# A change to a kernel

A Trainium2 kernel in Tile for eight cores. Each change is traced through the code before it is run; then its result is given, and at the end why.

## The inputs

From the reference program:

~~~python
kernel_name = 'mk_vit_tower_postln_d1_tok_img768_r4_76e0e3'
~~~

The reference program's inputs, by name, type and shape, before any split over the cores:

~~~text
x: bfloat16 [64, 3, 112, 112]
L0_tok_W: bfloat16 [192, 768]
L0_attn_w_attn: bfloat16 [192, 576]
L0_attn_b_attn: bfloat16 [576]
L0_attn_w_proj: bfloat16 [192, 192]
L0_attn_b_proj: bfloat16 [192]
L0_attn_rel_emb: bfloat16 [511, 16]
L0_ffn_Wg: bfloat16 [8, 192]
L0_ffn_bg: bfloat16 [8]
L0_ffn_Wqkv: bfloat16 [576, 192]
L0_ffn_bqkv: bfloat16 [576]
L0_ffn_Wproj: bfloat16 [192, 192]
L0_ffn_bproj: bfloat16 [192]
L0_ffn_A: bfloat16 [8, 16, 192]
L0_ffn_ba: bfloat16 [8, 16]
L0_ffn_Bm: bfloat16 [8, 576, 16]
L0_ffn_bb: bfloat16 [8, 576]
~~~

## The kernel

This version passes the check below.

~~~python
import numpy as np
import ml_dtypes
import concourse.bass as bass
import concourse.tile as tile
from concourse import mybir
from concourse.libnrt import PhysicalAddress, get_dma_mask_from_physical, logical_to_physical_core_id
BF = mybir.dt.bfloat16
F16 = mybir.dt.float16
F32 = mybir.dt.float32
ACTF = mybir.ActivationFunctionType
ALU = mybir.AluOpType
AX = mybir.AxisListType
T = 49
NP = 4
W = 64
NT = 8 * W
BIG = -1.0e30
ORDER = """
WM7 XR00 XR01 XP00 XP01 XE002 XE001 WT0 XE010 XE000 WT1 XR11 XE012 ED02 XE011 XR10 WE1:A XP11 WE0:D XP10 XE111
ED10 EM0 XE101 XE110 XE100 XE112 XE102 EM1 EE0:D EL0 QD000 Q00 EE1:A KW QD010 Q01 EL1 Qk00:A KX Qw00:A QD020
Qd00:D Q02 Qv01:A Qv00:A Qk01:D Qp00:P SA00 Qw02:A Qw01:D PC Qv02:A Qd01:D KY Qk02:D SB00 Qp01:D TM000 PCf:A
Sn00 PA Qp02:P QD030 Q03 PCe:D Sd00 Qd02:P SA01 Qv03:A PAe:D TT00 Qk03:D Qw03:D SB01 E00 Te00 Qp03:D PB Qd03:D
Sn01 Y00 PBe:A TM010 PD Sd01 Yl00 SA02 Yx00 PDe0:A SB02 Yy00 TT01 Sn02 PDe1:A Z00 Sd02 SA03 Te01 Zs00 SB03 E01
Zm00 Sn03 Y01 Zl00 TM020 Zx00 Yl01 TT02 Zh00 Yx01 Sd03 UD00 U0 Te02 E02 Yy01 Uh0:D Z01 Ul0 Y02 UD11 Zs01 Yl02
G0 Zm01 TM031 Yx02 Ga0 Zl01 Gb0 TT03 Zx01 Yy02 Gx0 Zh01 Z02 Gk0 Te03 Gr0 U1 Gw0 E03 Zs02 Uh1:A Gz0 Y03 Ul1 H0
Yl03 Zm02 G1 Hb0:D Yx03 Ha0:D Zl02 Ga1 Yy03 UD22 Zx02 Gb1 Zh02 Gx1 Z03 Gk1 U2 Gr1 Zs03 UD31 Uh2:A Gw1 Zm03 Gz1
Zl03 Ul2 H1 Zx03 Zh03 G2 Hb1:A Ha1:A Ga2 U3 Gb2 QD101 Uh3:A Q10 Gx2 Ul3 Gk2 G3 Gr2 Qk10:A QD111 Gw2 Ga3 Qv10:A
Q11 Gz2 Qd10:P Qw10:A Gb3 Qp10:D Gx3 H2 Gk3 Qk11:A Gr3 SA10 Gw3 Hb2:A Qp11:P Qd11:D Ha2:A TM100 SB10 Qv11:A Gz3
QD120 Q12 Qw11:A Sn10 H3 Qk12:A Sd10 SA11 Hb3:A SB11 Qd12:D Qp12:P Ha3:A TT10 Qw12:A Sn11 Qv12:A QD130 Q13 Te10
Sd11 SA12 Qk13:A TM110 SB12 TT11 Qv13:A Qd13:D Qw13:A Sn12 E11 Te11 E10 Y10 Qp13:D SA13 Sd12 Yl10 TM120 Y11
Yx10 SB13 TT12 Yl11 Yy10 Yx11 Sn13 Z10 Te12 E12 Yy11 Sd13 Y12 TM130 Z11 Zs10 Yl12 TT13 Zm10 Yx12 Zs11 Zl10 Yy12
Zx10 E13 Zm11 Te13 Zh10 O0 Z12 Zl11 Zs12 Y13 Zx11 Zm12 Zh11 O1 Yl13 Zl12 Yx13 Zx12 Yy13 Zh12 O2 Z13 Zs13 Zm13
Zl13 Zx13 Zh13 O3
"""
def input_shard_spec():
    return {"x": (("core_a", "core_b", "hbm"), None, None, None)}
def _consts():
    p = np.arange(128)
    ident = np.eye(128, dtype=np.float32)
    half = p // 64
    tok = p % 64
    ok = tok < T
    obd = ((half[:, None] == half[None, :]) & ok[:, None] & ok[None, :]).astype(np.float32)
    c = np.arange(32)
    obd32 = ((half[:, None] == (c // 16)[None, :]) & ok[:, None]).astype(np.float32)
    j = np.arange(T)
    i2 = ((tok[:, None] == j[None, :])).astype(np.float32)
    mask_s = np.where(j[None, :] > np.minimum(tok, T - 1)[:, None], BIG, 0.0).astype(np.float32)
    mask_t = np.where((tok[:, None] > j[None, :]) & ok[:, None], BIG, 0.0).astype(np.float32)
    slot_img = (p // 16) % 2
    sel = np.stack([(slot_img == 0), (slot_img == 1)], 1).astype(np.float32)
    mv4 = np.stack([((p // 16) % 4 == v) for v in range(4)], 1).astype(np.float32)
    parts = [("ident", ident), ("mv4", mv4), ("i2", i2), ("mask_s", mask_s), ("mask_t", mask_t), ("obd", obd),
             ("obd32", obd32), ("sel", sel)]
    offs, o = {}, 0
    for n, a in parts:
        offs[n] = (o, a.shape[1])
        o += a.shape[1]
    o += o % 2
    blob = np.zeros((128, o), np.float32)
    for n, a in parts:
        blob[:, offs[n][0]:offs[n][0] + a.shape[1]] = a
    return blob.astype(ml_dtypes.bfloat16), offs
def _ap(t, dims, offset=0):
    a = t
    return bass.AP(tensor=a.tensor, offset=a.offset + offset, ap=[list(a.ap[0])] + [list(d) for d in dims])
def kernel(tc: tile.TileContext, ins: dict, outs: list) -> None:
    nc = tc.nc
    out = outs[0]
    PE, ACT, DVE, POOL = nc.tensor, nc.scalar, nc.vector, nc.gpsimd
    blob, offs = _consts()
    cdram = nc.inline_tensor(blob, name="kconst")
    def cp(eng, o, i):
        if eng is ACT:
            ACT.copy(out=o, in_=i)
        else:
            eng.tensor_copy(out=o, in_=i)
    import contextlib
    with contextlib.ExitStack() as es:
        es.enter_context(nc.allow_low_precision("16-bit matmul operands"))
        wp = es.enter_context(tc.tile_pool(name="w", bufs=1))
        sb = es.enter_context(tc.tile_pool(name="sb", bufs=4))
        ps = es.enter_context(tc.tile_pool(name="ps", bufs=1, space=bass.MemoryType.PSUM))
        def bank(name):
            return ps.tile([128, 512], F32, tag="mm", bufs=4, name=name)
        def two(tag, name, dt=F32):
            return ps.tile([128, 2, 512 if dt is F32 else 1024], dt, tag=tag, name=name)
        ACT.preload_act_table_set("natural_log_exp_and_others")
        xs = wp.tile([84, 2, 1792], BF, name="xs")
        xv = ins["x"][:, :, :, :].flatten().rearrange("(h p f) -> p h f", h=2, p=84)
        ws = wp.tile([96, 2, 768], BF, name="ws")
        cs = wp.tile([128, blob.shape[1] - 128], BF, name="cs")
        idt = wp.tile([128, 128], BF, name="idt")
        wa = wp.tile([97, 2, 576], BF, name="wa")
        wa1 = wp.tile([97, 2, 2, 64], BF, name="wa1")
        rel = wp.tile([128, 16, 16], BF, name="rel")
        eb = [wp.tile([97, 192], BF, name=f"eb{a}") for a in range(2)]
        wqx = wp.tile([64, 9, 224], BF, name="wqx")
        las = wp.tile([128, 192], BF, name="las")
        wgs = wp.tile([8, 192], BF, name="wgs")
        bmx = wp.tile([64, 8, 9, 16], BF, name="bmx")
        bmr = wp.tile([64, 9, 96], BF, name="bmr")
        wq2 = wp.tile([128, 2, 576], BF, name="wq2")
        wg2 = wp.tile([97, 2, 136], BF, name="wg2")
        bm2 = wp.tile([104, 576], BF, name="bm2")
        wps = wp.tile([96, 2, 192], BF, name="wps")
        rv = ins["L0_attn_rel_emb"][0:T - 1, :]
        bmv = ins["L0_ffn_Bm"][:, :, :]
        SP = nc.sync
        zz = wp.tile([128, 512], BF, name="zz")
        wpj = [wp.tile([128, 2, 3, 192], BF, name=f"wpj{a}") for a in range(2)]
        DVE.memset(zz[:], 0.0)
        POOL.memset(rel[:], 0.0)
        POOL.memset(wpj[0][:], 0.0)
        SP.dma_start(out=xs[:, 0, :], in_=xv[:, 0, :])
        nc.scalar.dma_start(out=idt[:], in_=cdram[:, 0:128])
        SP.dma_start(out=ws[:], in_=ins["L0_tok_W"][:, :].rearrange("(c p) d -> p c d", p=96))
        nc.scalar.dma_start(out=xs[:, 1, :], in_=xv[:, 1, :])
        SP.dma_start(out=wa[0:96, :, :], in_=ins["L0_attn_w_attn"][:, :].rearrange("(c p) o -> p c o", p=96))
        nc.scalar.dma_start(out=wa[96:97, 0, :], in_=ins["L0_attn_b_attn"][:].unsqueeze(0))
        SP.dma_start(out=cs[:], in_=cdram[:, 128:])
        SP.dma_start(out=rel[1:T, 4:16, :],
                     in_=bass.AP(tensor=rv.tensor, offset=rv.offset, ap=[[16, T - 1], [0, 12], [1, 16]]))
        SP.dma_start(out=eb[0][96:97, :], in_=ins["L0_attn_b_proj"][:].unsqueeze(0))
        SP.dma_start(out=wqx[:, :, 0:192], in_=ins["L0_ffn_Wqkv"][:, :].rearrange("(k p) c -> p k c", p=64))
        SP.dma_start(out=las[:], in_=ins["L0_ffn_A"][:, :, :].rearrange("e r c -> (e r) c"))
        SP.dma_start(out=wgs[:], in_=ins["L0_ffn_Wg"][:, :])
        SP.dma_start(out=bmx[:].rearrange("p e k r -> p (e k) r"),
                     in_=bass.AP(tensor=bmv.tensor, offset=bmv.offset, ap=[[16, 64], [1024, 72], [1, 16]]))
        for v in range(4):
            for ii in range(2):
                r = 32 * v + 16 * ii
                SP.dma_start(out=wpj[0][r:r + 16, ii, :, :],
                             in_=ins["L0_attn_w_proj"][:, :].rearrange("(g p) c -> p g c", p=64)[16 * v:16 * v + 16, :, :])
        SP.dma_start(out=wps[:], in_=ins["L0_ffn_Wproj"][:, :].rearrange("(k p) c -> p k c", p=96))
        SP.dma_start(out=wg2[96:97, 0, 0:8], in_=ins["L0_ffn_bg"][:].unsqueeze(0))
        SP.dma_start(out=wg2[96:97, 0, 8:136], in_=ins["L0_ffn_ba"][:, :].rearrange("e r -> (e r)").unsqueeze(0))
        bq = ins["L0_ffn_bqkv"][:]
        bb = ins["L0_ffn_bb"][:, :]
        for rows, dst, src, n in ((1, wq2[96:97, 0, :], bq, 0), (8, bm2[96:104, :], bb, 576)):
            for c0, o0, step, wd in ((0, 0, 192, 128), (256, 128, 192, 64)):
                SP.dma_start(out=dst[:, c0:c0 + 2 * wd].rearrange("p (a b) -> p a b", a=2),
                             in_=bass.AP(tensor=src.tensor, offset=src.offset + o0,
                                         ap=[[n or 576, rows], [step, 2], [1, wd]]))
            SP.dma_start(out=dst[:, 384:576],
                         in_=bass.AP(tensor=src.tensor, offset=src.offset + 384, ap=[[n or 576, rows], [1, 192]]))
        SP.dma_start(out=eb[1][96:97, :], in_=ins["L0_ffn_bproj"][:].unsqueeze(0))
        def C(n, rows=128):
            o, w = offs[n]
            return cs[0:rows, o - 128:o - 128 + w]
        hT = [wp.tile([128, 2, NT], F16, name=f"hT{a}") for a in range(2)]
        hlo = [wp.tile([96, 2, NT], F16, name=f"hlo{a}") for a in range(2)]
        hwT = wp.tile([104, NT], F16, name="hwT")
        qq = [wp.tile([128, 2, 4, 2 * W], F16, name=f"qq{p}") for p in range(NP)]
        vb = [wp.tile([128, 12, 32], F16, name=f"vb{p}") for p in range(NP)]
        yT = [wp.tile([128, 168], F16, name=f"yT{p}") for p in range(NP)]
        eps = wp.tile([128, 1], F32, name="eps")
        idf = wp.tile([128, 128], F32, name="idf")
        id16 = wp.tile([128, 128], F16, name="id16")
        wT = wp.tile([128, 6, 192], BF, name="wT")
        xT = wp.tile([128, 2, 2, 3, 4 * W], BF, name="xT")
        wpp = wp.tile([96, 24, 2, 16], BF, name="wpp")
        otile = wp.tile([128, NP, 192], BF, name="otile")
        mx = wp.tile([128, 4, 2, T], F16, name="mx")
        i2x = wp.tile([128, T, 12], BF, name="i2x")
        sel32 = wp.tile([128, 2], F32, name="sel32")
        p64 = lambda v: v.rearrange("p (n t) -> p n t", t=W)[:, :, T:W]
        for p in range(NP):
            DVE.memset(vb[p][:], 0.0)
        DVE.memset(hT[0][96:97, 0, :], 1.0)
        POOL.memset(p64(hlo[0][:].rearrange("p c t -> p (c t)")), 0.0)
        POOL.memset(p64(hT[0][0:96, :, :].rearrange("p c t -> p (c t)")), 0.0)
        for p in range(NP):
            POOL.memset(p64(qq[p][:].rearrange("p g v t -> p (g v t)")), 0.0)
            POOL.memset(yT[p][:, 147:168], 0.0)
        POOL.memset(eps[:], 1e-5)
        POOL.tensor_copy(out=wa1[0:96, :, :, :],
                         in_=wa[0:96, :, 0:384].rearrange("p c (a b) -> p c a b", a=2)[:, :, :, 128:192])
        POOL.tensor_copy(out=wa1[96:97, 0, :, :],
                         in_=wa[96:97, 0, 0:384].rearrange("p (a b) -> p a b", a=2)[:, :, 128:192])
        POOL.tensor_copy(out=mx[:], in_=C("mv4").unsqueeze(2).unsqueeze(3).broadcast_to([128, 4, 2, T]))
        POOL.tensor_copy(out=i2x[:], in_=C("i2").unsqueeze(2).broadcast_to([128, T, 12]))
        POOL.tensor_copy(out=sel32[:], in_=C("sel"))
        POOL.tensor_copy(out=idf[:], in_=idt[:])
        POOL.tensor_copy(out=id16[:], in_=idt[:])
        POOL.memset(hT[1][96:97, 0, :], 1.0)
        for t in eb:
            POOL.memset(t[0:96, 96:192], 0.0)
            POOL.tensor_copy(out=t[0:96, 0:96], in_=idt[0:96, 0:96])
        def KW():
            POOL.tensor_copy(out=wqx[:, :, 192:224].rearrange("p k (e r) -> p k e r", e=2),
                             in_=bmx[:, 0:2, :, :].rearrange("p e k r -> p k e r"))
        def KX():
            POOL.tensor_copy(out=bmr[:].rearrange("p k (e r) -> p k e r", e=6),
                             in_=bmx[:, 2:8, :, :].rearrange("p e k r -> p k e r"))
        def KY():
            POOL.tensor_copy(out=wpp[:], in_=wps[:].rearrange("p k c -> p (k c)").rearrange(
                "p (n d) -> p n d", d=16).unsqueeze(2).broadcast_to([96, 24, 2, 16]))
        def toks(v, i0, n):
            return v[:, i0 * W:(i0 + n) * W].rearrange("p (i t) -> p i t", i=n)[:, :, 0:T]
        def sl(p):
            return slice(2 * p * W, (2 * p + 2) * W)
        def mm(o, lhsT, rhs, start=False, stop=False):
            PE.matmul(o, lhsT=lhsT, rhs=rhs, start=start, stop=stop, skip_group_check=True)
        def mk(n, dt=F32):
            return ps.tile([128, 512 if dt is F32 else 1024], dt, tag="mm", bufs=4, name=n)
        live = {}
        def WM(n):
            w_ps = mk("warm")
            for i in range(n):
                mm(w_ps[:], zz[:, 0:128], zz[:], True, True)
        def DU():
            WM(1)
        def XR(h, q):
            xr = live["xr", h, q] = sb.tile([84, 7, 8, 16], BF, name="xr")
            cp((DVE, ACT)[q], xr[:], xs[:, h, q * 896:q * 896 + 896].rearrange("p (y w z) -> p w y z", y=8, w=7))
        def XP(h, q):
            xr = live["xr", h, q]
            x_ps = live["x", h, q] = two(("S", "ST")[q], "xps", BF)[:, 0, :] if h else mk("xps", BF)[:]
            for w in range(7):
                PE.transpose(x_ps[:, w * 84:w * 84 + 84], xr[:, w, :, :].rearrange("p y z -> p (y z)"), idt[0:84, 0:84])
        def XE(h, q, c):
            src = _ap(live["x", h, q], [[21, 4], [1, 7], [84, 7]], offset=c * 7)
            dst = xT[:, h, q, c, :].rearrange("p (b t) -> p b t", t=W)[:, :, 0:T].rearrange("p b (y x) -> p b y x", y=7)
            cp((ACT, DVE)[q], dst, src)
        def WT(u):
            wt_ps = live["w", u] = mk("wtps", BF)[:, 0:576].rearrange("p (k c) -> p k c", k=3)
            for k in range(3):
                for c in range(2):
                    kk = u * 3 + k
                    PE.transpose(wt_ps[:, k, c * 96:(c + 1) * 96], ws[:, c, kk * 128:(kk + 1) * 128], idt[0:96, 0:96])
        def WE(u, eng):
            cp(eng, wT[:, u * 3:u * 3 + 3, :], live["w", u])
        def fill(t, n):
            for i in range(n):
                mm(t[:], zz[:, 0:128], zz[:], True, True)
        def ED(h, n):
            fill(live.setdefault(("h", h), mk("hps")), n)
        def EM(h):
            h_ps = live["h", h]
            for m in range(2):
                n = 0
                for c in range(3):
                    for q in range(2):
                        mm(h_ps[0:96, m * 196:m * 196 + 196], wT[:, c * 2 + q, m * 96:(m + 1) * 96],
                           toks(xT[:, h, q, c, :], 0, 4), n == 0 and m == 0, n == 5)
                        n += 1
        def hview(t, h):
            return t[0:96, :, 4 * h * W:4 * (h + 1) * W].rearrange("p c (i t) -> p c i t", t=W)[:, :, :, 0:T]
        def EE(h, eng):
            cp(eng, hview(hT[0], h), live["h", h][0:96, 0:392].rearrange("p (c i t) -> p c i t", c=2, t=T))
        def EL(h):
            DVE.tensor_tensor(out=hview(hlo[0], h), in0=live["h", h][0:96, 0:392].rearrange("p (c i t) -> p c i t", c=2, t=T),
                              in1=hview(hT[0], h), op=ALU.subtract)
        qdst = {0: 0, 1: 64, 3: 128, 4: 192, 2: 256, 5: 320, 6: 384, 7: 448, 8: 512}
        def PA():
            t_ps = live["pa"] = mk("wqps", BF)
            for k in range(9):
                PE.transpose(t_ps[0:96, qdst[k]:qdst[k] + 64], wqx[:, k, 0:96], idt[0:64, 0:64])
        def PAe(eng):
            cp(eng, wq2[0:96, 0, :], live["pa"][0:96, 0:576])
        def PB():
            t_ps = live["pb"] = mk("wqps", BF)
            for k in range(9):
                PE.transpose(t_ps[:, qdst[k]:qdst[k] + 64], wqx[:, k, 96:224], idt[0:64, 0:64])
        def PBe(eng):
            cp(eng, wq2[:, 1, :], live["pb"][:, 0:576])
        def PC():
            t_ps = live["pc"] = mk("bmps", BF)
            for k in range(9):
                PE.transpose(t_ps[0:96, qdst[k]:qdst[k] + 64], bmr[:, k, :], idt[0:64, 0:64])
            g = t_ps[0:96, 576:848].rearrange("p (c o) -> p c o", c=2)
            for c in range(2):
                PE.transpose(g[:, c, 8:136], las[:, c * 96:(c + 1) * 96], idt[:])
            for c in range(2):
                PE.transpose(g[:, c, 0:8], wgs[:, c * 96:(c + 1) * 96], idt[0:8, 0:8])
        def PCe(eng):
            cp(eng, wg2[0:96, :, :], live["pc"][0:96, 576:848].rearrange("p (c o) -> p c o", c=2))
        def PCf(eng):
            cp(eng, bm2[0:96, :], live["pc"][0:96, 0:576])
        def PD():
            t_ps = live["pd"] = mk("wpps", BF)
            for g in range(3):
                for k in range(2):
                    PE.transpose(t_ps[:, g * 192 + k * 96:g * 192 + (k + 1) * 96],
                                 wpp[:, k * 12 + g * 4:k * 12 + g * 4 + 4, :, :].rearrange("p n i d -> p (n i d)"),
                                 idt[0:96, 0:96])
        def PDe(ii, eng):
            src = live["pd"][:, 0:576].rearrange("p (g c) -> p g c", g=3)
            if eng is ACT:
                ACT.activation(out=wpj[1][:, ii, :, :], in_=src, func=ACTF.Copy, scale=sel32[:, ii:ii + 1])
            else:
                DVE.tensor_scalar(out=wpj[1][:, ii, :, :], in0=src, scalar1=sel32[:, ii:ii + 1], scalar2=None,
                                  op0=ALU.mult)
        qks, pts, h2s, tgs, dds, yzs = {}, {}, {}, {}, {}, {}
        def Q(a, p):
            h = hT[a]
            m_ps = live["q", p]
            t0 = toks(h[0:97, 0, :], 2 * p, 2)
            t1 = toks(h[0:(128 if a else 96), 1, :], 2 * p, 2)
            for u in range(3):
                o = m_ps[:, u * 2 * T:(u + 1) * 2 * T]
                if a:
                    mm(o, wq2[0:97, 0, u * 128:u * 128 + 128], t0, u == 0)
                    mm(o, wq2[:, 1, u * 128:u * 128 + 128], t1)
                    mm(o, bm2[:, u * 128:u * 128 + 128], toks(hwT[:], 2 * p, 2), False, True)
                else:
                    w0 = wa1[0:97, 0, :, :].rearrange("p a b -> p (a b)") if u == 2 else wa[0:97, 0, u * 192:u * 192 + 128]
                    w1 = wa1[0:96, 1, :, :].rearrange("p a b -> p (a b)") if u == 2 else wa[0:96, 1, u * 192:u * 192 + 128]
                    mm(o, w0, t0, u == 0)
                    mm(o, w1, t1, False, u == 0)
                    if u:
                        mm(o, rel[:].rearrange("p s d -> p (s d)")[:, (64 if u == 1 else 0):(192 if u == 1 else 128)],
                           idt[:, 0:T].unsqueeze(1).broadcast_to([128, 2, T]), False, True)
            v_ps = m_ps[:, 6 * T:6 * T + 192]
            if a:
                mm(v_ps, h[0:97, 0, sl(p)], wq2[0:97, 0, 384:576])
                mm(v_ps, h[:, 1, sl(p)], wq2[:, 1, 384:576])
                mm(v_ps, hwT[:, sl(p)], bm2[:, 384:576], False, True)
            else:
                mm(v_ps, h[0:97, 0, sl(p)], wa[0:97, 0, 384:576])
                mm(v_ps, h[0:96, 1, sl(p)], wa[0:96, 1, 384:576], False, True)
        def QD(a, p, n):
            live["q", p] = mk("qkv")
            fill(live["q", p], n)
        def Qk(a, p, eng):
            qk = qks[a, p] = sb.tile([128, 3, 2, T], F16, name="qk")
            cp(eng, qk[:], live["q", p][:, 0:6 * T].rearrange("p (u i t) -> p u i t", u=3, t=T))
        def Qm(eng, a, p, g, r):
            o = qq[p][128 - r:128, g, :, :].rearrange("p v (i t) -> p v i t", t=W)[:, :, :, 0:T]
            eng.tensor_tensor(out=o, in0=qks[a, p][0:r, 2 * g, :, :].unsqueeze(1).broadcast_to([r, 4, 2, T]),
                              in1=mx[0:r, :, :, :], op=ALU.mult)
        def Qd(a, p, eng):
            Qm(eng, a, p, 0, 128)
        def Qp(a, p, eng):
            Qm(eng, a, p, 1, 64)
        def Qv(a, p, eng):
            cp(eng, vb[p][0:T, :, 0:16], live["q", p][0:T, 6 * T:6 * T + 192].rearrange("p (h d) -> p h d", d=16))
        def Qw(a, p, eng):
            cp(eng, vb[p][64:64 + T, :, 16:32],
               live["q", p][64:64 + T, 6 * T:6 * T + 192].rearrange("p (h d) -> p h d", d=16))
        groups = ((64, 0, 0, 1), (64, 1, 1, 2), (0, 0, 2, 0))
        def blk(t, pos):
            b, c = pos // 2, (pos % 2) * 256
            return t[:, b, c:c + 196]
        def all3(t):
            return _ap(t[:, 0, :], [[256, 3], [1, 196]])
        def causal(t, name):
            for r0, pos in ((64, 0), (0, 2), (64, 1)):
                for ii in range(2):
                    r = slice(r0, r0 + 64)
                    mm(blk(t, pos)[64 * ii:64 * ii + 64, :], idt[r, r],
                       C(name)[r, :].unsqueeze(1).broadcast_to([64, 4, T]), pos != 1)
        def kof(a, p, r0, g, ii):
            return qks[a, p][r0:r0 + 64, 1 + g, ii, :]
        def SA(a, p):
            s_ps = live["s"] = two("S", "s_ps")
            if a == 0:
                causal(s_ps, "mask_s")
            heads(a, p, (groups[0], groups[2]))
        def SB(a, p):
            heads(a, p, (groups[1],))
        def heads(a, p, gs):
            s_ps = live["s"]
            for v in range(4):
                for r0, g, pos, grp in gs:
                    for ii in range(2):
                        mm(blk(s_ps, pos)[64 * ii:64 * ii + 64, v * T:v * T + T],
                           qq[p][r0:r0 + 64, g, v, ii * W:ii * W + W], kof(a, p, r0, g, ii),
                           a == 1 and v == 0 and pos != 1, True)
        def Sn(a, p):
            nm = live["nm", p] = sb.tile([128, 12], BF, name="nm")
            DVE.tensor_reduce(out=nm[:].rearrange("p (g v) -> p g v", g=3),
                              in_=all3(live["s"]).rearrange("p g (v j) -> p g v j", v=4),
                              axis=AX.X, op=ALU.max, negate=True)
        def Sd(a, p):
            nm = live["nm", p]
            dd = dds[a, p] = sb.tile([128, T, 12], BF, name="dd")
            DVE.tensor_tensor(out=dd[:], in0=i2x[:], in1=nm[:].unsqueeze(1).broadcast_to([128, T, 12]), op=ALU.mult)
        def TM(a, p, nd):
            t_ps = live["t"] = two("ST", "t_ps")
            for i in range(nd):
                mm(t_ps[:, 1, 256:512], zz[:, 0:128], zz[:, 0:256], True, True)
            if a == 0:
                causal(t_ps, "mask_t")
        def TT(a, p):
            t_ps = live["t"]
            for pos in (0, 1, 2):
                mm(blk(t_ps, pos), C("obd"), dds[a, p][:, :, pos * 4:pos * 4 + 4].rearrange("p i h -> p h i"),
                   a == 1 and pos != 1)
            for gs in ((groups[0], groups[2]), (groups[1],)):
                for r0, g, pos, grp in gs:
                    for ii in range(2):
                        mm(blk(t_ps, pos)[64 * ii:64 * ii + T, :], kof(a, p, r0, g, ii),
                           qq[p][r0:r0 + 64, g, :, ii * W:ii * W + T], False, True)
        def Te(a, p):
            t_ps = live["t"]
            pt = pts[a, p] = sb.tile([128, 3, 4, T], F16, name="pt")
            ACT.activation(out=pt[:].rearrange("p g v i -> p g (v i)"), in_=all3(t_ps), func=ACTF.Exp, scale=0.25)
        def E(a, p):
            yz = yzs[a, p] = mk("yz")
            z_ps = yz[:, 294:486]
            mm(z_ps, hT[a][0:97, 0, sl(p)], eb[a][:], True)
            mm(z_ps[:, 96:192], hT[a][0:96, 1, sl(p)], idt[0:96, 0:96])
            if a == 0:
                for c in range(2):
                    mm(z_ps[:, c * 96:c * 96 + 96], hlo[0][:, c, sl(p)], idt[0:96, 0:96])
        def Y(a, p):
            pt, y_ps = pts[a, p], yzs[a, p][:, 0:294]
            for r0, g, pos, grp in groups:
                for v in range(4):
                    mm(y_ps[32 * v:32 * v + 32, pos * T:pos * T + T], vb[p][:, 4 * grp + v, :], pt[:, pos, v, :],
                       False, True)
            for v in range(4):
                mm(y_ps[32 * v:32 * v + 32, 147:294], C("obd32"), pt[:, :, v, :], False, True)
        def Yl(a, p):
            rs = live["rs", p] = sb.tile([128, 147], F32, name="rs")
            ACT.activation(out=rs[:], in_=yzs[a, p][:, 147:294], func=ACTF.Ln)
        def Yx(a, p):
            rs = live["rs", p]
            ACT.activation(out=rs[:], in_=rs[:], func=ACTF.Exp, scale=-1.0)
        def Yy(a, p):
            DVE.tensor_tensor(out=yT[p][:, 0:147], in0=yzs[a, p][:, 0:147], in1=live["rs", p][:], op=ALU.mult)
        def Z(a, p):
            z_ps = yzs[a, p][:, 294:486]
            for r0, g, pos, grp in groups:
                for ii in range(2):
                    mm(z_ps[64 * ii:64 * ii + 64, :], yT[p][:, pos * T:pos * T + 64], wpj[a][:, ii, grp, :],
                       False, pos == 2)
        def Zs(a, p):
            st6 = live["st6", p] = sb.tile([128, 6], F32, name="st6")
            DVE.bn_stats(out=st6[:], in_=yzs[a, p][:, 294:486])
        def Zm(a, p):
            mv = live["mv", p] = sb.tile([128, 2], F32, name="mv")
            DVE.bn_aggr(out=mv[:], in_=live["st6", p][:])
        def Zl(a, p):
            rstd = live["rstd", p] = sb.tile([128, 1], F32, name="rstd")
            ACT.activation(out=rstd[:], in_=live["mv", p][:, 1:2], func=ACTF.Ln, bias=eps[:], scale=1.0)
        def Zx(a, p):
            rstd = live["rstd", p]
            ACT.activation(out=rstd[:], in_=rstd[:], func=ACTF.Exp, scale=-0.5)
        def Zh(a, p):
            z_ps, mv, rstd = yzs[a, p][:, 294:486], live["mv", p], live["rstd", p]
            if a == 0:
                h2 = h2s[p] = sb.tile([128, 192], F32, name="h2")
                ho = h2[:]
            else:
                ho = otile[:, p, :]
            DVE.tensor_scalar(out=ho, in0=z_ps, scalar1=mv[:, 0:1], scalar2=rstd[:], op0=ALU.subtract, op1=ALU.mult)
        def UD(p, n):
            tgs[p] = mk("tg")
            fill(tgs[p], n)
        def U(p):
            tg = tgs[p]
            x_ps = tg[0:96, 0:256].rearrange("p (c t) -> p c t", c=2)
            for c in range(2):
                PE.transpose(x_ps[:, c, :], h2s[p][:, c * 96:(c + 1) * 96], idf[:])
        def Uh(p, eng):
            cp(eng, hT[1][0:96, :, sl(p)], tgs[p][0:96, 0:256].rearrange("p (c t) -> p c t", c=2))
        def Ul(p):
            DVE.tensor_tensor(out=hlo[1][:, :, sl(p)], in0=tgs[p][0:96, 0:256].rearrange("p (c t) -> p c t", c=2),
                              in1=hT[1][0:96, :, sl(p)], op=ALU.subtract)
        def G(p):
            h = hT[1]
            g_ps = tgs[p][:, 256:392]
            mm(g_ps, h[0:97, 0, sl(p)], wg2[0:97, 0, :], True)
            mm(g_ps, h[0:96, 1, sl(p)], wg2[0:96, 1, :])
            for c in range(2):
                mm(g_ps[:, 0:8], hlo[1][:, c, sl(p)], wg2[0:96, c, 0:8], False, c == 1)
        def Ga(p):
            m8 = live["m8", p] = sb.tile([128, 8], F32, name="m8")
            DVE.max(out=m8[:], in_=tgs[p][:, 256:264])
        def Gb(p):
            lm = live["lm", p] = sb.tile([128, 8], F32, name="lm")
            DVE.tensor_scalar(out=lm[:], in0=tgs[p][:, 256:264], scalar1=live["m8", p][:, 0:1], scalar2=None,
                              op0=ALU.subtract)
        def Gx(p):
            ex = live["ex", p] = sb.tile([128, 8], F32, name="ex")
            sm = live["sm", p] = sb.tile([128, 1], F32, name="sm")
            ACT.activation(out=ex[:], in_=live["lm", p][:], func=ACTF.Exp, accum_out=sm[:])
        def Gr(p):
            ri = live["ri", p] = sb.tile([128, 1], F32, name="ri")
            DVE.reciprocal(out=ri[:], in_=live["sm", p][:])
        def Gk(p):
            mk_ = live["mk", p] = sb.tile([128, 8], F32, name="mk")
            DVE.scalar_tensor_tensor(out=mk_[:], in0=tgs[p][:, 256:264], scalar=live["m8", p][:, 1:2],
                                     in1=live["ex", p][:], op0=ALU.is_ge, op1=ALU.mult)
        def Gw(p):
            hw = dds["hw", p] = sb.tile([128, 136], F16, name="hw")
            DVE.tensor_scalar(out=hw[:, 128:136], in0=live["mk", p][:], scalar1=live["ri", p][:], scalar2=2.0,
                              op0=ALU.mult, op1=ALU.mult)
        def Gz(p):
            hw = dds["hw", p]
            DVE.tensor_tensor(out=hw[:, 0:128].rearrange("p (e r) -> p e r", r=16),
                              in0=tgs[p][:, 264:392].rearrange("p (e r) -> p e r", r=16),
                              in1=hw[:, 128:136].unsqueeze(2).broadcast_to([128, 8, 16]), op=ALU.mult)
        def H(p):
            hw = dds["hw", p]
            x16 = tgs[p][:, 0:256].bitcast(F16)
            PE.transpose(x16[96:128, 0:128], hw[:, 0:32], id16[:])
            PE.transpose(x16[0:104, 128:256], hw[:, 32:136], id16[:])
        def Ha(p, eng):
            cp(eng, hT[1][96:128, 1, sl(p)], tgs[p][:, 0:256].bitcast(F16)[96:128, 0:128])
        def Hb(p, eng):
            cp(eng, hwT[:, sl(p)], tgs[p][:, 0:256].bitcast(F16)[0:104, 128:256])
        gath = nc.dram_tensor("gath", (NP, 8, 2, T * 192), BF)
        cc = es.enter_context(tc.collective(replica_groups=[list(range(8))], shared_outs=[gath[:, :, :, :]], sems=NP))
        def O(p):
            for arm in tc.SwitchCoreId([mybir.EngineType.Pool], n=256):
                rank = arm.logical % 8
                root = logical_to_physical_core_id(arm.logical - rank, arm.node_id_4, trn_type="TRN2")
                pa = PhysicalAddress.from_phys(root, node_id=arm.node_id_4)
                if rank:
                    for ii in range(2):
                        cc.remote_dma(gath[p, rank, ii, :].rearrange("(t e) -> t e", t=T),
                                      otile[64 * ii:64 * ii + T, p, :], remote_sem=cc.sems[p], pid=pa.pnc,
                                      routing_id=pa.rid, dma_engine_mask=get_dma_mask_from_physical(arm.pa.phys, root))
                else:
                    if p == 0:
                        cc.wait_entry_barrier(synchronizes=[gath[:, :, :, :]])
                    mates = [logical_to_physical_core_id(arm.logical + r, arm.node_id_4, trn_type="TRN2")
                             for r in range(1, 8)]
                    n = 2 * sum(bin(get_dma_mask_from_physical(m, root)).count("1") for m in mates)
                    cc.wait_inc(cc.sems[p], n, acquire=[gath[p, :, :, :]])
                    g = gath[p, :, :, :]
                    o = out[:, :, :]
                    m, rn = T * 24, 2 * T * 192
                    nc.gpsimd.dma_start(
                        out=bass.AP(tensor=o.tensor, offset=o.offset + (NP + p) * rn,
                                    ap=[[m, 16], [NP * rn, 7], [1, m]]),
                        in_=bass.AP(tensor=g.tensor, offset=g.offset + rn, ap=[[m, 16], [rn, 7], [1, m]]))
            for ii in range(2):
                SP.dma_start(out=out[2 * p + ii, :, :], in_=otile[64 * ii:64 * ii + T, p, :])
        fns = dict(locals())
        with tc.manual_schedule(engines={mybir.EngineType.PE, mybir.EngineType.Activation, mybir.EngineType.DVE,
                                         mybir.EngineType.Pool}):
            for step in ORDER.split():
                name, _, eng = step.partition(":")
                fn = name.rstrip("0123456789")
                fns[fn](*(int(c) for c in name[len(fn):]), **({"eng": {"A": ACT, "D": DVE, "P": POOL}[eng]} if eng else {}))
~~~

## The check

Each version is built for the chip and then run in the instruction-level simulator with its race detector on. The run must end, and the outputs must be finite and agree with the reference within bounds. A version can fail by a data race, a semaphore race, a deadlock, NaN or inf, wrong values, a read of memory that it has not written, or a refusal by the build. The simulator fills memory that was never written with NaN and refuses most reads of bytes that still belong to an earlier tile. Tile gives a tile its slot at its first write; tiles of one tag take their slots in the order in which the code first writes them, while other ready work may be reordered; a deadlock over slots is found when the kernel is built.

## Change 1, to the kernel above

~~~diff
--- before.py
+++ after.py
@@ -20,17 +20,16 @@
 ED10 EM0 XE101 XE110 XE100 XE112 XE102 EM1 EE0:D EL0 QD000 Q00 EE1:A KW QD010 Q01 EL1 Qk00:A KX Qw00:A QD020
 Qd00:D Q02 Qv01:A Qv00:A Qk01:D Qp00:P SA00 Qw02:A Qw01:D PC Qv02:A Qd01:D KY Qk02:D SB00 Qp01:D TM000 PCf:A
 Sn00 PA Qp02:P QD030 Q03 PCe:D Sd00 Qd02:P SA01 Qv03:A PAe:D TT00 Qk03:D Qw03:D SB01 E00 Te00 Qp03:D PB Qd03:D
-Sn01 Y00 PBe:A TM010 PD Sd01 Yl00 SA02 Yx00 PDe0:A SB02 Yy00 TT01 Sn02 PDe1:A Z00 Sd02 SA03 Te01 Zs00 SB03 E01
-Zm00 Sn03 Y01 Zl00 TM020 Zx00 Yl01 TT02 Zh00 Yx01 Sd03 UD00 U0 Te02 E02 Yy01 Uh0:D Z01 Ul0 Y02 UD11 Zs01 Yl02
-G0 Zm01 TM031 Yx02 Ga0 Zl01 Gb0 TT03 Zx01 Yy02 Gx0 Zh01 Z02 Gk0 Te03 Gr0 U1 Gw0 E03 Zs02 Uh1:A Gz0 Y03 Ul1 H0
-Yl03 Zm02 G1 Hb0:D Yx03 Ha0:D Zl02 Ga1 Yy03 UD22 Zx02 Gb1 Zh02 Gx1 Z03 Gk1 U2 Gr1 Zs03 UD31 Uh2:A Gw1 Zm03 Gz1
-Zl03 Ul2 H1 Zx03 Zh03 G2 Hb1:A Ha1:A Ga2 U3 Gb2 QD101 Uh3:A Q10 Gx2 Ul3 Gk2 G3 Gr2 Qk10:A QD111 Gw2 Ga3 Qv10:A
-Q11 Gz2 Qd10:P Qw10:A Gb3 Qp10:D Gx3 H2 Gk3 Qk11:A Gr3 SA10 Gw3 Hb2:A Qp11:P Qd11:D Ha2:A TM100 SB10 Qv11:A Gz3
-QD120 Q12 Qw11:A Sn10 H3 Qk12:A Sd10 SA11 Hb3:A SB11 Qd12:D Qp12:P Ha3:A TT10 Qw12:A Sn11 Qv12:A QD130 Q13 Te10
-Sd11 SA12 Qk13:A TM110 SB12 TT11 Qv13:A Qd13:D Qw13:A Sn12 E11 Te11 E10 Y10 Qp13:D SA13 Sd12 Yl10 TM120 Y11
-Yx10 SB13 TT12 Yl11 Yy10 Yx11 Sn13 Z10 Te12 E12 Yy11 Sd13 Y12 TM130 Z11 Zs10 Yl12 TT13 Zm10 Yx12 Zs11 Zl10 Yy12
-Zx10 E13 Zm11 Te13 Zh10 O0 Z12 Zl11 Zs12 Y13 Zx11 Zm12 Zh11 O1 Yl13 Zl12 Yx13 Zx12 Yy13 Zh12 O2 Z13 Zs13 Zm13
-Zl13 Zx13 Zh13 O3
+Sn01 Y00 PBe:A TM010 PD Sd01 SA02 Yr00 PDe0:A SB02 Yy00 TT01 Sn02 PDe1:A Z00 Sd02 SA03 Te01 Zs00 SB03 E01 Zm00
+Sn03 Y01 TM020 Zx00:P TT02 Zh00 Yr01 Sd03 UD00 U0 Te02 E02 Yy01 Uh0:D Z01 Ul0 Y02 UD11 Zs01 G0 Zm01 TM031 Yr02
+Ga0 Gb0 TT03 Zx01:P Yy02 Gx0 Zh01 Z02 Gk0 Te03 Gr0 U1 Gw0 E03 Zs02 Uh1:A Gz0 Y03 Ul1 H0 Zm02 G1 Hb0:D Yr03
+Ha0:D Ga1 Yy03 UD22 Zx02:P Gb1 Zh02 Gx1 Z03 Gk1 U2 Gr1 Zs03 UD31 Uh2:A Gw1 Zm03 Gz1 Ul2 H1 Zx03:P Zh03 G2 Hb1:A
+Ha1:A Ga2 U3 Gb2 QD101 Uh3:A Q10 Gx2 Ul3 Gk2 G3 Gr2 Qk10:A QD111 Gw2 Ga3 Qv10:A Q11 Gz2 Qd10:P Qw10:A Gb3
+Qp10:D Gx3 H2 Gk3 Qk11:A Gr3 SA10 Gw3 Hb2:A Qp11:P Qd11:D Ha2:A TM100 SB10 Qv11:A Gz3 QD120 Q12 Qw11:A Sn10 H3
+Qk12:A Sd10 SA11 Hb3:A SB11 Qd12:D Qp12:P Ha3:A TT10 Qw12:A Sn11 Qv12:A QD130 Q13 Te10 Sd11 SA12 Qk13:A TM110
+SB12 TT11 Qv13:A Qd13:D Qw13:A Sn12 E11 Te11 E10 Y10 Qp13:D SA13 Sd12 TM120 Y11 Yr10 SB13 TT12 Yy10 Yr11 Sn13
+Z10 Te12 E12 Yy11 Sd13 Y12 TM130 Z11 Zs10 TT13 Zm10 Yr12 Zs11 Yy12 Zx10:A E13 Zm11 Te13 Zh10 O0 Z12 Zs12 Y13
+Zx11:A Zm12 Zh11 O1 Yr13 Zx12:A Yy13 Zh12 O2 Z13 Zs13 Zm13 Zx13:A Zh13 O3
 """
 def input_shard_spec():
     return {"x": (("core_a", "core_b", "hbm"), None, None, None)}
@@ -383,16 +382,15 @@
                 mm(t_ps[:, 1, 256:512], zz[:, 0:128], zz[:, 0:256], True, True)
             if a == 0:
                 causal(t_ps, "mask_t")
-        def TT(a, p):
-            t_ps = live["t"]
-            for pos in (0, 1, 2):
-                mm(blk(t_ps, pos), C("obd"), dds[a, p][:, :, pos * 4:pos * 4 + 4].rearrange("p i h -> p h i"),
-                   a == 1 and pos != 1)
             for gs in ((groups[0], groups[2]), (groups[1],)):
                 for r0, g, pos, grp in gs:
                     for ii in range(2):
                         mm(blk(t_ps, pos)[64 * ii:64 * ii + T, :], kof(a, p, r0, g, ii),
-                           qq[p][r0:r0 + 64, g, :, ii * W:ii * W + T], False, True)
+                           qq[p][r0:r0 + 64, g, :, ii * W:ii * W + T], a == 1 and pos != 1)
+        def TT(a, p):
+            t_ps = live["t"]
+            for pos in (0, 1, 2):
+                mm(blk(t_ps, pos), C("obd"), dds[a, p][:, :, pos * 4:pos * 4 + 4].rearrange("p i h -> p h i"), False, True)
         def Te(a, p):
             t_ps = live["t"]
             pt = pts[a, p] = sb.tile([128, 3, 4, T], F16, name="pt")
@@ -413,12 +411,9 @@
                        False, True)
             for v in range(4):
                 mm(y_ps[32 * v:32 * v + 32, 147:294], C("obd32"), pt[:, :, v, :], False, True)
-        def Yl(a, p):
+        def Yr(a, p):
             rs = live["rs", p] = sb.tile([128, 147], F32, name="rs")
-            ACT.activation(out=rs[:], in_=yzs[a, p][:, 147:294], func=ACTF.Ln)
-        def Yx(a, p):
-            rs = live["rs", p]
-            ACT.activation(out=rs[:], in_=rs[:], func=ACTF.Exp, scale=-1.0)
+            DVE.reciprocal(out=rs[:], in_=yzs[a, p][:, 147:294])
         def Yy(a, p):
             DVE.tensor_tensor(out=yT[p][:, 0:147], in0=yzs[a, p][:, 0:147], in1=live["rs", p][:], op=ALU.mult)
         def Z(a, p):
@@ -433,12 +428,14 @@
         def Zm(a, p):
             mv = live["mv", p] = sb.tile([128, 2], F32, name="mv")
             DVE.bn_aggr(out=mv[:], in_=live["st6", p][:])
-        def Zl(a, p):
+        def Zx(a, p, eng):
             rstd = live["rstd", p] = sb.tile([128, 1], F32, name="rstd")
-            ACT.activation(out=rstd[:], in_=live["mv", p][:, 1:2], func=ACTF.Ln, bias=eps[:], scale=1.0)
-        def Zx(a, p):
-            rstd = live["rstd", p]
-            ACT.activation(out=rstd[:], in_=rstd[:], func=ACTF.Exp, scale=-0.5)
+            var = live["mv", p][:, 1:2]
+            if eng is ACT:
+                ACT.activation(out=rstd[:], in_=var, func=ACTF.Ln, bias=eps[:], scale=1.0)
+                ACT.activation(out=rstd[:], in_=rstd[:], func=ACTF.Exp, scale=-0.5)
+            else:
+                POOL.tensor_scalar(out=rstd[:], in0=var, scalar1=1e-5, scalar2=-0.5, op0=ALU.add, op1=ALU.pow)
         def Zh(a, p):
             z_ps, mv, rstd = yzs[a, p][:, 294:486], live["mv", p], live["rstd", p]
             if a == 0:
~~~

### Trace

1. The diff, in order.
 - ORDER: `Yl`/`Yx` become `Yr`; `Zl` goes; `Zx` gains an engine (`:P` in layer 0, `:A` in layer 1). `TM` and `TT` keep their relative places.
 - `TM`/`TT`: the six key-query matmuls move from the end of `TT` to the end of `TM`, with start `a == 1 and pos != 1`. The `obd` matmul becomes the last one, start False. Tag "ST", two banks.
 - `Yr`: DVE reciprocal, PSUM `yzs[..][:,147:294]` to the F32 tile `rs`.
 - `Zx`: allocates `rstd`; ScalarE does Ln then Exp, or GpSimd does add then pow, from `mv[:,1:2]`.

2. ORDER: does every name resolve, and does each producer come first? `Yr00` follows `Y00` and precedes `Yy00`, `Z00`. In the middle, `Y11 Yr10 SB13 TT12 Yy10 Yr11` has `Y10` before `Yr10`. At the end, `Yr13 Zx12:A Yy13` follows `Y13`. `Zx00:P` follows `Zm00`, `Zx11:A` follows `Zm11`, and `Zx13:A` follows `Zm13`, each ahead of its `Zh`. No `Yl`, `Yx` or `Zl` token is left in the new list.

3. Does `TM` now read operands before they exist? It needs `qks[a, p]` and `qq[p]` groups 0 and 1.
 - `TM000`: `Qk00:A`, `Qd00:D`, `Qp00:P` all stand before it.
 - `TM031` (p=3): `Qk03`, `Qd03`, `Qp03` are rows earlier.
 - `TM100`: `Qk10:A`, `Qd10:P`, `Qp10:D` precede `TM100`.
 - `TM130`: `Qp13:D` precedes it.
 Tile derives the cross-engine waits from these accesses, so the moved reads have their writers.

4. Is there a slot cycle on "ST" (one slot)? `TM010` follows `Te00`, `TM020` follows `Te01`, `TM031` follows `Te02`, `TM100` follows `Te03`, and `TM130` follows `Te12`. Each new tile is first written after the last reader of the old one in code order. PE waiting there does not hold back an ACT `Te` whose own `TT` was already issued. `rs` and `rstd` have four slots, one per p, and layer 1's p=0 comes after the layer 0 readers. No cycle appears.

5. Engine legality. `DVE.reciprocal` takes one PSUM input and writes fp32 SBUF. `POOL.tensor_scalar` touches only `mv` and `rstd` in SBUF, [128,1] fp32, with immediates; the Trainium skill's ban on GpSimd with PSUM is not met. Row sums at 147:294 are positive, because each `obd32` column sums 49 exponentials, so the reciprocal is finite. The two ACT instructions in `Zx` are a read-after-write on `rstd`, tracked by Tile. Variance plus 1e-5 is positive for pow.

6. PSUM accumulation in layer 0. `causal(t_ps, "mask_t")` runs first with `r = slice(r0, r0 + 64)`, so M is 64: rows 0-63 and 64-127 of all three blocks are written. Start is True for pos 0 and 2; pos 1 shares bank 0 with pos 0 and comes later. All 128 rows and 196 columns belong to the tile before anything accumulates. The moved matmuls have start False here, and `obd` adds last. Swapping the order only changes rounding; masked entries stay near -1e30. This half is sound.

7. Layer 1, first trip: `TM100`, nd=0. The fill loop runs zero times and `causal` is skipped. The first writes are `blk(t_ps, pos)[64 * ii:64 * ii + T, :]`, T=49.
 - pos 0, ii 0: rows 0-48, bank 0 columns 0-195, start True.
 - pos 0, ii 1: rows 64-112, start True.
 - pos 2: the same rows in bank 1, start True.
 - pos 1: the same rows, bank 0 columns 256-451, start False onto cleared bits, so it overwrites.
 Rows 49-63 and 113-127 are written by none of the six.

8. What does `TT10` do to those rows? `mm(blk(t_ps, pos), C("obd"), ..., False, True)` has M=128 and no start. Formerly this very matmul carried the start in layer 1 and wrote all 128 rows first. By the Trainium skill's PSUM page, the written bit on trn2 is one per 32-partition quadrant and fp32 column: a matmul of M=49 clears and then sets the bits of both its quadrants, and on inactive partitions 49-63 the bit is set with the data untouched. A later matmul without first_mm then accumulates onto stale data there. Hence rows 49-63 and 113-127 are read and added to, though this tile never wrote them.

9. What lies in those rows? The slot's previous tile is the layer 0, p=3 `t_ps`. There `mask_t` is 0 for tok >= 49, `obd` is 0 in those columns, and the key-query product stops at row 48, so the bytes hold 0. Numerically 0 plus 0 gives exp(0)=1 in `pt`, and `vb` and `obd32` are zero in those rows. Wrong finite values therefore do not follow. The bytes, however, still belong to the earlier tile, and the check refuses such a read.

10. Could the rows be overwritten instead? With bits held per element, the start would leave rows 49-63 clear and `obd` would overwrite them with 0; the kernel would be right. This branch stays open. Middle and last trips, `TM120` and `TM130`, repeat step 7 with the same rows.

11. Does `Te` read anything else unwritten? `all3` covers columns 0-195 and 256-451 of bank 0 and 0-195 of bank 1, on 128 rows. Only the rows of step 8 are in question.

12. Weighing. The softmax and rstd changes close, as do order and slots. The one opening is layer 1, where a 49-row start now precedes a 128-row accumulate. Under the quadrant bits of the PSUM page it is met on every schedule at `TT10`, as a read of an earlier tile's bytes. Under per-element bits nothing fails. The forecast is a refused stale read, with a substantial chance of a pass.

Verdict before the run: it reads memory that it has not written, or goes out of bounds (chance of passing: 42 in 100).

### Result

The version was refused by the build.

~~~text
AssertionError: tensor_scalar on nc.gpsimd: op0=add and op1=pow must each be one of bypass, add, subtract, mult, max, min, is_equal, is_gt, is_ge, is_le, is_lt, the Pool engine's TENSOR_SCALAR op set (neuron-cc: NCC_IXCG966 "Instruction engine check failed (Pool)"; a bit-vector op pair is a Vector-engine-only form there, NCC_IBIR766). not_equal and the bit-vector ops run on nc.vector.tensor_scalar; divide, pow, mod and abs_max on neither engine's tensor_scalar
~~~

## Trying a fix

The message refuses a `tensor_scalar` on `nc.gpsimd` with `op0=add` and `op1=pow`. That is the Pool branch of `Zx`, reached first at `Zx00:P`; the change set it off. `add` is in the printed op set and `pow` is not; the message also excludes `pow` from the Vector engine's form. Step 5 checked the operands' memory and the sign, not the operation. The four layer 0 calls, `Zx00:P` to `Zx03:P`, share this fault. A repair must supply (variance + 1e-5) to the power -0.5 from legal instructions. The `ACT` branch already does so with `Ln` and `Exp`, so the four tokens go to `A` and the illegal branch leaves. Moving the same call to `DVE` would be refused too. The fused `Zx`, `Yr` and the new `TM`/`TT` order stay.

~~~diff
--- before.py
+++ after.py
@@ -22,7 +22,7 @@
 Sn00 PA Qp02:P QD030 Q03 PCe:D Sd00 Qd02:P SA01 Qv03:A PAe:D TT00 Qk03:D Qw03:D SB01 E00 Te00 Qp03:D PB Qd03:D
 Sn01 Y00 PBe:A TM010 PD Sd01 SA02 Yr00 PDe0:A SB02 Yy00 TT01 Sn02 PDe1:A Z00 Sd02 SA03 Te01 Zs00 SB03 E01 Zm00
-Sn03 Y01 TM020 Zx00:P TT02 Zh00 Yr01 Sd03 UD00 U0 Te02 E02 Yy01 Uh0:D Z01 Ul0 Y02 UD11 Zs01 G0 Zm01 TM031 Yr02
-Ga0 Gb0 TT03 Zx01:P Yy02 Gx0 Zh01 Z02 Gk0 Te03 Gr0 U1 Gw0 E03 Zs02 Uh1:A Gz0 Y03 Ul1 H0 Zm02 G1 Hb0:D Yr03
-Ha0:D Ga1 Yy03 UD22 Zx02:P Gb1 Zh02 Gx1 Z03 Gk1 U2 Gr1 Zs03 UD31 Uh2:A Gw1 Zm03 Gz1 Ul2 H1 Zx03:P Zh03 G2 Hb1:A
+Sn03 Y01 TM020 Zx00:A TT02 Zh00 Yr01 Sd03 UD00 U0 Te02 E02 Yy01 Uh0:D Z01 Ul0 Y02 UD11 Zs01 G0 Zm01 TM031 Yr02
+Ga0 Gb0 TT03 Zx01:A Yy02 Gx0 Zh01 Z02 Gk0 Te03 Gr0 U1 Gw0 E03 Zs02 Uh1:A Gz0 Y03 Ul1 H0 Zm02 G1 Hb0:D Yr03
+Ha0:D Ga1 Yy03 UD22 Zx02:A Gb1 Zh02 Gx1 Z03 Gk1 U2 Gr1 Zs03 UD31 Uh2:A Gw1 Zm03 Gz1 Ul2 H1 Zx03:A Zh03 G2 Hb1:A
 Ha1:A Ga2 U3 Gb2 QD101 Uh3:A Q10 Gx2 Ul3 Gk2 G3 Gr2 Qk10:A QD111 Gw2 Ga3 Qv10:A Q11 Gz2 Qd10:P Qw10:A Gb3
 Qp10:D Gx3 H2 Gk3 Qk11:A Gr3 SA10 Gw3 Hb2:A Qp11:P Qd11:D Ha2:A TM100 SB10 Qv11:A Gz3 QD120 Q12 Qw11:A Sn10 H3
@@ -432,9 +432,6 @@
             rstd = live["rstd", p] = sb.tile([128, 1], F32, name="rstd")
             var = live["mv", p][:, 1:2]
-            if eng is ACT:
-                ACT.activation(out=rstd[:], in_=var, func=ACTF.Ln, bias=eps[:], scale=1.0)
-                ACT.activation(out=rstd[:], in_=rstd[:], func=ACTF.Exp, scale=-0.5)
-            else:
-                POOL.tensor_scalar(out=rstd[:], in0=var, scalar1=1e-5, scalar2=-0.5, op0=ALU.add, op1=ALU.pow)
+            eng.activation(out=rstd[:], in_=var, func=ACTF.Ln, bias=eps[:], scale=1.0)
+            eng.activation(out=rstd[:], in_=rstd[:], func=ACTF.Exp, scale=-0.5)
         def Zh(a, p):
             z_ps, mv, rstd = yzs[a, p][:, 294:486], live["mv", p], live["rstd", p]
~~~

All eight `Zx` calls now use the two activations, so no `pow` reaches the build. Each stands after its `Zm` and before its `Zh`, so no wait cycle is added. The open risk is the one of steps 7 to 10: in layer 1 the 49-row matmuls start the tile and the 128-row `obd` matmul then adds onto rows 49-63 and 113-127. A refusal there is about as likely as a pass. Chance of passing: 46 in 100.

The patched version read memory that it had not written, or went out of bounds.

~~~text
concourse.bass_interp.WorkerFailure: Worker process crashed during simulation: 1 (exit code 1), 2 (exit code 1), 3 (exit code 1), 4 (exit code 1), 5 (exit code 1), 6 (exit code 1), 7 (exit code 1), 8 (exit code 1)
Worker 1 raised RuntimeError: Attempt to read data for psum tensor t_ps_976 (id: 37) accessed memory that's potentially conflicting with
- t_ps_744 (line 86, id: 30)
(The other workers' errors are in this exception's `raised`, and on stderr.)
~~~

### A second try, on top of the first

The first cause was right and its fault is gone: the build passes, and the fault it hid shows. Worker 1 reads PSUM tensor `t_ps_976` over bytes that may belong to `t_ps_744`: two `TM` tiles of tag "ST", by likely reading the first of layer 1 and the last of layer 0. Steps 7 to 9 found it. In layer 1 `causal` is skipped and the six matmuls write only rows 0-48 and 64-112; the `obd` matmul in `TT`, now without start, adds on rows 49-63 and 113-127 too. The moved start in `TM` set it off. Some write must own all 128 rows and 196 columns before that sum. `dds` is not ready at `TM`, so `obd` cannot go first; a zero product from `zz`, started as `causal` is, supplies it and adds nothing.

~~~diff
--- before.py
+++ after.py
@@ -383,9 +383,12 @@
             if a == 0:
                 causal(t_ps, "mask_t")
+            else:
+                for pos in (0, 1, 2):
+                    mm(blk(t_ps, pos), zz[:, 0:128], zz[:, 0:196], pos != 1)
             for gs in ((groups[0], groups[2]), (groups[1],)):
                 for r0, g, pos, grp in gs:
                     for ii in range(2):
                         mm(blk(t_ps, pos)[64 * ii:64 * ii + T, :], kof(a, p, r0, g, ii),
-                           qq[p][r0:r0 + 64, g, :, ii * W:ii * W + T], a == 1 and pos != 1)
+                           qq[p][r0:r0 + 64, g, :, ii * W:ii * W + T], False)
         def TT(a, p):
             t_ps = live["t"]
~~~

Three zero matmuls write every row and column of the blocks; position 0 clears bank 0, position 1 overwrites its own columns, and position 2 clears bank 1. The nine matmuls after them only add, over bytes of this tile, so the stale read closes and rows 49-63 and 113-127 hold 0. No tile or engine is added and the slot wait stays in `TM`. What remains is a later fault not yet reached, such as a value bound. Chance of passing: 90 in 100.

The patched version passed the check.

The run confirms the patched version in the simulator; it was not run on a chip. No run tested the second patch without the first. Together they cure both faults, but layer 0's rstd returns from GpSimd to ScalarE, so that part of the change is given up. "`dds` is not ready at `TM`" holds only for `TM100` in layer 1: `Sd11`, `Sd12` and `Sd13` precede their `TM`. The six matmuls could instead follow a starting `obd` in `TT`.

## Why change 1 failed

The deciding rule comes from the build's message: `pow` runs on neither engine's `tensor_scalar`. Before the change, `Zl` and `Zx` issued `Ln` and `Exp` on ScalarE, and the kernel had no `pow`.

The second run adds a PSUM rule, the one that step 8 gives for trn2: a matmul sets written bits over whole 32-partition quadrants on its columns, so a wider matmul without start adds to rows that its tile never wrote. Before the change, the layer 1 `obd` matmuls came first and wrote all 128 rows.

On a chip. The build refuses this version, so no program exists and nothing reaches a chip.

The trace in hindsight. Step 5 went wrong. It named `POOL.tensor_scalar`, checked memory, shape, dtype and immediates, and added "Variance plus 1e-5 is positive for pow". That `pow` is an op the Pool engine accepts was assumed. The printed line shows `op1=ALU.pow`, the only `pow` in the kernel and a transcendental moved off ScalarE; the Trainium skill gives transcendentals to ScalarE, which was reason to doubt it. The message prints the exact op list.

Steps 7 and 8 hold, and the first try's run bears them out: once the build passed, the simulator refused a read of an earlier tile's bytes. That also settles the doubt of step 10: with bits per element `obd` would have overwritten those rows and read nothing. The patched version writes them first and passes.

Step 12 forecast a real fault, but not the one that the build meets first. Its statements that the rstd change closes, that layer 1 is the one opening and that nothing fails under per-element bits were false, as was step 10's claim that the kernel would then be right: the `pow` is refused whatever the bits do.

To carry over. When a change moves a computation to another engine, check each ALU op of the new instruction against that engine's op set, not only its memory, shape and dtype; here `pow` in a GpSimd `tensor_scalar` was refused. When it moves the start of a PSUM sum, check that the new first matmuls write every row that a later one adds to.
